# A change to a kernel

A Trainium2 kernel in raw Bass. Each change is traced through the code before it is run; then its result is given, and at the end why.

## The inputs

From the reference program:

~~~python
kernel_name = 'mk_adaln_d1_jaxref_r8_4af303'
_drawn_inputs = setup_inputs
def setup_inputs(seed: int=0):
    np.random.seed(seed)
    _w = jnp.asarray
    def _L0_attn_setup():
        import jax, jax.numpy as jnp
        import numpy as np
        D = 128
        H = 16
        HD = D // H
        EPS = 1e-06
        def _rmsnorm(x, w):
            xf = x.astype(jnp.float32)
            var = jnp.mean(xf * xf, axis=-1, keepdims=True)
            return (w * (xf * jax.lax.rsqrt(var + EPS))).astype(x.dtype)
        key = jax.random.key(seed)
        ks = jax.random.split(key, 10)
        B, N = (2, 256)
        s = 0.02
        return {'x': jax.random.normal(ks[0], (B, N, D), jnp.float32), 'Wq': jax.random.normal(ks[1], (D, D + H), jnp.float32) * s, 'bq': jnp.zeros((D + H,), jnp.float32), 'Wk': jax.random.normal(ks[2], (D, D), jnp.float32) * s, 'bk': jnp.zeros((D,), jnp.float32), 'Wv': jax.random.normal(ks[3], (D, D), jnp.float32) * s, 'bv': jnp.zeros((D,), jnp.float32), 'Wo': jax.random.normal(ks[4], (D, D), jnp.float32) * s, 'bo': jnp.zeros((D,), jnp.float32), 'qn_w': jnp.ones((HD,), jnp.float32), 'kn_w': jnp.ones((HD,), jnp.float32)}
    _L0_attn_in = _L0_attn_setup()
    def _L0_ffn_setup():
        import jax, jax.numpy as jnp
        import numpy as np
        TOP_K = 2
        key = jax.random.key(seed)
        k1, k2, k3 = jax.random.split(key, 3)
        B, S, H, E, D = (4, 128, 128, 32, 128)
        x = jax.random.normal(k1, (B, S, H), dtype=jnp.float32)
        router_w = jax.random.normal(k2, (E, H), dtype=jnp.float32) * (1.0 / np.sqrt(H))
        bound = float(np.sqrt(6.0 / ((1.0 + 0.01 ** 2) * H)))
        expert_weights = jax.random.uniform(k3, (E, H, D), dtype=jnp.float32, minval=-bound, maxval=bound)
        return {'x': x, 'router_w': router_w, 'expert_weights': expert_weights}
    _L0_ffn_in = _L0_ffn_setup()
    _L0_c = _w((lambda *s: np.random.randn(*s).astype(np.float32) * 0.05)(32, 128))
    _L0_wmod = _w((lambda *s: np.random.randn(*s).astype(np.float32) * 0.05)(128, 6 * 128) * 128 ** (-0.5))
    _d = {'L0_attn_x': _L0_attn_in['x'], 'L0_attn_Wq': _L0_attn_in['Wq'], 'L0_attn_bq': _L0_attn_in['bq'], 'L0_attn_Wk': _L0_attn_in['Wk'], 'L0_attn_bk': _L0_attn_in['bk'], 'L0_attn_Wv': _L0_attn_in['Wv'], 'L0_attn_bv': _L0_attn_in['bv'], 'L0_attn_Wo': _L0_attn_in['Wo'], 'L0_attn_bo': _L0_attn_in['bo'], 'L0_attn_qn_w': _L0_attn_in['qn_w'], 'L0_attn_kn_w': _L0_attn_in['kn_w'], 'L0_ffn_router_w': _L0_ffn_in['router_w'], 'L0_ffn_expert_weights': _L0_ffn_in['expert_weights'], 'L0_c': _L0_c, 'L0_wmod': _L0_wmod}
    _x0 = _d['L0_attn_x']
    _d['L0_attn_x'] = jax.random.normal(jax.random.fold_in(jax.random.key(seed), 1), (32, 256, 128), dtype=_x0.dtype)
    del _x0
    return _d
def setup_inputs(seed=0):
    import zlib
    import numpy as np
    out = dict(_drawn_inputs(seed))
    spreads = {'L0_attn_bq': (0.0, 0.8),
     'L0_attn_bk': (0.0, 2.0),
     'L0_attn_bv': (0.0, 0.8),
     'L0_attn_bo': (0.0, 0.3),
     'L0_attn_qn_w': (1.0, 0.6),
     'L0_attn_kn_w': (1.0, 0.6)}
    factors = {'L0_attn_Wq': 8.0, 'L0_attn_Wk': 8.0, 'L0_attn_Wv': 8.0, 'L0_attn_Wo': 8.0}
    for name, (base, spread) in spreads.items():
        noise = np.random.default_rng([zlib.crc32(name.encode()), seed]).standard_normal(out[name].shape)
        drawn = base * np.exp(spread * noise) if base else spread * noise
        out[name] = jnp.asarray(drawn.astype(out[name].dtype))
    for name, factor in factors.items():
        out[name] = (out[name] * factor).astype(out[name].dtype)
    return out
~~~

## The kernel

This version passes the check below. Parts that the changes do not touch are left out, as marked.

~~~python
import numpy as np
import concourse.bass as bass
import concourse.mybir as mybir
F32 = mybir.dt.float32
BF16 = mybir.dt.bfloat16
I32 = mybir.dt.int32
U32 = mybir.dt.uint32
ALU = mybir.AluOpType
ACT = mybir.ActivationFunctionType
AX = mybir.AxisListType
P = 128
NB, NT = 32, 256
TB = NT // P
H, HD = 16, 8
E, TOPK = 32, 2
# ... lines 16 to 24 left out
MAX_UNITS = (TOPK * TOK + E * (UR - 1)) // UR
# ... lines 26 to 29 left out
LEAST = TOPK * TOK // UR
# ... lines 31 to 44 left out
def build(nc, x, Wq, bq, Wk, bk, Wv, bv, Wo, bo, qn_w, kn_w, router_w, expert_w, c_in, wmod, out):
    from contextlib import ExitStack
    ctx = ExitStack()
    def sb(name, shape, dt=F32):
        return ctx.enter_context(nc.sbuf_tensor(name, shape, dt))
# ... lines 50 to 55 left out
    with ctx:
# ... lines 57 to 117 left out
        qn = sb("qn", [P, TB, 2 * P])
        parts = sb("parts", [P, 2, 3, NT], BF16)
        rest = sb("rest", [P, 2, NT])
        q_aug = [sb(f"q_aug{i}", [P, H, NT], BF16) for i in range(2)]
        k_aug = [sb(f"k_aug{i}", [P, H, NT], BF16) for i in range(2)]
        negmax = sb("negmax", [P, TB, H])
        msplit = sb("msplit", [P, TB, 2, H])
        mlead = sb("mlead", [P, TB, H], BF16)
        mrows = sb("mrows", [2 * H, NT], BF16)
        v_aug = [sb(f"v_aug{i}", [P, TB, H, VW]) for i in range(2)]
        eg = sb("eg", [P, 2, TB, H])
        pr = sb("pr", [P, PR, TB, NT])
        oT = sb("oT", [P, GROUPS, NT])
        den = sb("den", [P, TB, H])
        fac = sb("fac", [P, TB, H])
        on = sb("on", [P, TB, P])
        onT = sb("onT", [P, NT])
        x_o = sb("x_o", [P, 2, TB, P])
        mod_o = sb("mod_o", [P, 2, 4, P])
        xga = sb("xga", [P, TB, P])
        x1 = sb("x1", [P, 2, TB, P])
        xh2 = sb("xh2", [P, TB, P])
        h2a = sb("h2a", [P, TB, P])
        h2 = sb("h2", [P, 2, TB, P])
        h2T = sb("h2T", [P, NT])
        lg = sb("lg", [P, TB, E])
        top = sb("top", [P, TB, 8])
        topi = sb("topi", [P, TB, 8], U32)
        dlg = sb("dlg", [P, TB, E + TOPK])
        elg = sb("elg", [P, TB, E + TOPK])
        esum = sb("esum", [P, TB])
        rsum = sb("rsum", [P, TB])
        oh = sb("oh", [P, TOPK, TB, E])
        mask = sb("mask", [P, TB, E], BF16)
        carry = sb("carry", [P, E])
        rk = sb("rk", [P, TB, E])
        ohr = sb("ohr", [P, TOPK, TB, E])
        slot = sb("slot", [P, 2, TOPK * TB], U32)
        slot_all = sb("slot_all", [P, NB * TOPK * TB])
        idx_all = sb("idx_all", [P, NB * TOPK * TB])
        p_all = sb("p_all", [P, NB * TOPK * TB])
        ucount = sb("ucount", [P, E], I32)
        nunit = sb("nunit", [P, E])
        uend = sb("uend", [P, E])
        ubeg = sb("ubeg", [P, E])
        ufirst = sb("ufirst", [P, E])
        uge = sb("uge", [P, E])
        uin = sb("uin", [P, E])
        usel = sb("usel", [P, 2, E])
        ucol = sb("ucol", [P, 2])
        table = sb("table", [P, 2 * P], I32)
        xs_sb = [sb(f"xs{i}", [P, TG, P]) for i in range(XB)]
        xsT = [sb(f"xsT{i}", [P, TG * P]) for i in range(XB)]
        ys_sb = [sb(f"ys{i}", [P, TG, P]) for i in range(2)]
        NPAIR = NB * TOPK * TB
        CH = 32
        ohd = sb("ohd", [P, CH, E])
        ohd2 = sb("ohd2", [P, CH, E])
        dsl = sb("dsl", [P, NPAIR])
        gidx_f = sb("gidx_f", [P, NPAIR])
        gidx = sb("gidx", [P, NPAIR], I32)
        gi = sb("gi", [P, 2, TOPK * TB], U32)
# ... lines 180 to 186 stand in the diff
        st_ps = [ps(f"st_ps{i}", [P, TB, NT]) for i in range(3)]
        mx_ps = [ps(f"mx_ps{i}", [P, TB, NT]) for i in range(2)]
        o_ps = ps("o_ps", [P, 512])
        misc = [ps(f"misc{i}", [P, 512]) for i in range(2)]
        in_bank = [t[:].rearrange("p a b -> p (a b)") for t in st_ps] + [o_ps[:]]
        out_bank = [t[:].rearrange("p a b -> p (a b)") for t in mx_ps] + [t[:] for t in misc]
        loads, w_ld = sem("loads"), sem("w_ld")
        c_ld, wm_ld = sem("c_ld"), sem("wm_ld")
        aug_z, ones_ld = sem("aug_z"), sem("ones_ld")
        we_ld = sem("we_ld")
        perm = sem("perm")
        gp_const = sem("gp_const")
        dve_const = sem("dve_const")
        s_exp = sem("s_exp")
        s_e1 = sem("s_e1")
        s_sc = sem("s_sc")
        cT_ps, cT_done, mod_ps, mod_sb, rwT_ps, rwT_done, saT_ps, saT_d, caT_d, bias_ps, bias_sb, bias_st = (
            sem(n) for n in ("cT_ps", "cT_done", "mod_ps", "mod_sb", "rwT_ps", "rwT_done", "saT_ps", "saT_d", "caT_d", "bias_ps",
                             "bias_sb", "bias_st"))
        clamp = sem("clamp")
        mod_st = sem("mod_st")
        xp_ld = [sem(f"xp_ld{i}") for i in range(2)]
        bp_ld = [sem(f"bp_ld{i}") for i in range(2)]
        xo_ld = [sem(f"xo_ld{i}") for i in range(2)]
        st_d, mv_d, lnv_d, y_d, n1_d, n1b_d, rstd_d, shift_d, xh1_d, wqb_d = (
            sem(n) for n in ("st_d", "mv_d", "lnv_d", "y_d", "n1_d", "n1b_d", "rstd_d", "shift_d", "xh1_d", "wqb_d"))
        hT_ps, hT_d, qkv_ps, qkv_d = (sem(n) for n in ("hT_ps", "hT_d", "qkv_ps", "qkv_d"))
        sq_d, ss_d, lnm_d, r0_d, n2_d, n2b_d, rr_d, qn_d = (
            sem(n) for n in ("sq_d", "ss_d", "lnm_d", "r0_d", "n2_d", "n2b_d", "rr_d", "qn_d"))
        qkT_ps, hi_d, rest_d, mid_d, lo_d = (sem(n) for n in ("qkT_ps", "hi_d", "rest_d", "mid_d", "lo_d"))
        parts_st = sem("parts_st")
        aug_ld = [[sem(f"aug_ld{i}{j}") for j in range(2)] for i in range(2)]
        mps_r, mx_d = sem("mps_r"), sem("mx_d")
        mlead_d, mwide_d, msplit_d, mT_ps, mrows_d = (sem(n) for n in ("mlead_d", "mwide_d", "msplit_d", "mT_ps", "mrows_d"))
        mrow_ld = sem("mrow_ld")
        v_d, eg_d = sem("v_d"), sem("eg_d")
        st_r, exp_d = sem("st_r"), sem("exp_d")
        pv_d, oT_d = sem("pv_d"), sem("oT_d")
        o2_ps, den_d, fac_d, on_d = sem("o2_ps"), sem("den_d"), sem("fac_d"), sem("on_d")
        onT_ps, onT_d, wo_ps, xga_d, wob_d, x1_done = (
            sem(n) for n in ("onT_ps", "onT_d", "wo_ps", "xga_d", "wob_d", "x1_done"))
        x1_st = [sem(f"x1_st{i}") for i in range(2)]
        xh2_d, h2a_d, h2_d = (sem(n) for n in ("xh2_d", "h2a_d", "h2_d"))
        h2T_ps, h2T_d, lg_ps, lg_d, top_d, topi_d, dlg_d, elg_d, esum_d, rsum_d, p_d, idxa_d, oh_d, mask_d = (
            sem(n) for n in ("h2T_ps", "h2T_d", "lg_ps", "lg_d", "top_d", "topi_d", "dlg_d", "elg_d", "esum_d",
                             "rsum_d", "p_d", "idxa_d", "oh_d", "mask_d"))
        rank_ps, rk_d, carry_d, ohr_d, slot_d, slota_d = (
            sem(n) for n in ("rank_ps", "rk_d", "carry_d", "ohr_d", "slot_d", "slota_d"))
        scat = [sem(f"scat{i}") for i in range(2)]
        tab = sem("tab")
        tab_ps, table_d, lead_st = (sem(n) for n in ("tab_ps", "table_d", "lead_st"))
        xs_ld = [sem(f"xs_ld{i}") for i in range(XB)]
        xsT_ps, xsT_d, ye_ps, ye_d = sem("xsT_ps"), sem("xsT_d"), sem("ye_ps"), sem("ye_d")
        ys_st = [sem(f"ys_st{i}") for i in range(2)]
        look = sem("look")
        gidx_d, gi_d = sem("gidx_d"), sem("gi_d")
        yg_ld = [sem(f"yg_ld{i}") for i in range(2)]
        f_ld = [sem(f"f_ld{i}") for i in range(2)]
        yw_d, yc_d, yb_d, of_d = sem("yw_d"), sem("yc_d"), sem("yb_d"), sem("of_d")
        out_st = [sem(f"out_st{i}") for i in range(2)]
        def score_bank(b, h):
            return (h + b.par) % 3
        def score_bank_read(b, h):
            return -2 if b.par or h > 1 else -1
        def wait(eng, s, n):
            if isinstance(n, int) and n <= 0:
                return
            eng.wait_ge(s, n)
# ... lines 255 to 303 left out
        def group_rows(engine, n, lo, most):
            start = n * (UG * XB) + lo
            cols = table[0:1, start:start + UG * XB] if isinstance(start, int) else table[0:1, bass.ds(start, UG * XB)]
            return nc.values_load_multi_w_load_instructions(cols, engines=[engine], min_val=0, max_val=most,
                                                            skip_runtime_bounds_check_because="the table holds rows and columns of whole units only")[1]
        def load_group(eng, rows, i):
            for k in range(UG):
                eng.dma_start(xs_sb[i][:, k * TB:(k + 1) * TB, :],
                              xs_d[bass.ds(rows[i * UG + k], UR), :].rearrange("(p k) f -> p k f", k=TB)).then_inc(xs_ld[i], 16)
        def rows_complete(eng):
            for i in range(2):
                eng.wait_ge(scat[i], 16 * TOPK * TB * NB // 2)
# ... lines 316 to 319 left out
        def _(sp):
# ... lines 321 to 328 left out
            def load_x(dst, s, b):
                sp.dma_start(dst, x[b].rearrange("(p t) f -> p t f", t=TB) if isinstance(b, int)
                             else x[bass.ds(b, 1)].rearrange("o (p t) f -> (o p) t f", t=TB)).then_inc(s, 16)
            def mod_rows(dst, s, b, lo, n):
                row = mod_d[b, lo * P:(lo + n) * P] if isinstance(b, int) else \
                    mod_d[bass.ds(b, 1), lo * P:(lo + n) * P].rearrange("o f -> (o f)")
# ... lines 335 to 340 left out
            def load_bias(b):
# ... lines 342 to 344 left out
                row = bias_d[b.n] if isinstance(b.n, int) else bias_d[bass.ds(b.n, 1)].rearrange("o f -> (o f)")
# ... lines 346 to 354 left out
            def store_x1(b):
                wait(sp, x1_done, b.n + 1)
                dst = x1_d[b.n] if isinstance(b.n, int) else x1_d[bass.ds(b.n, 1)].rearrange("o t f -> (o t) f")
                sp.dma_start(dst.rearrange("(p t) f -> p t f", t=TB), x1[:, b.par]).then_inc(x1_st[b.par], 16)
            @of_batch
            def store_parts(b):
# ... lines 361 to 366 left out
                for a, n in enumerate(TERMS):
                    sp.dma_start(q_d[b.par, row:row + n].rearrange("a p t -> p a t"),
                                 parts[:, 0, a:a + 1, :].broadcast_to([P, n, NT])).then_inc(parts_st, 16)
# ... lines 370 to 416 left out
            def final_loads(b, nth, par):
                wait(sp, of_d, b - 1)
                src = x1_d[b] if isinstance(b, int) else x1_d[bass.ds(b, 1)].rearrange("o t f -> (o t) f")
                sp.dma_start(x1_f[:, par], src.rearrange("(p t) f -> p t f", t=TB)).then_inc(f_ld[par], 16)
                mod_rows(gb_f[:, par], f_ld[par], b, GB, 1)
            def final_store(b, par):
                wait(sp, of_d, b + 1)
                dst = out[b] if isinstance(b, int) else out[bass.ds(b, 1)].rearrange("o t f -> (o t) f")
# ... lines 425 to 436 left out
        def _(gp):
# ... lines 438 to 444 left out
            for dst, pattern, mult in (
                (iota_e, [[1, E]], 0), (iota_p, [[1, 1]], 1), (iota_c, [[P, E]], 0), (pad_row, [[1, 1]], REGION), (past_pad, [[1, 1]], UR - REGION), (unit0, [[REGION // UR, E]], 0), (carry, [[REGION, E]], 0),
            ):
                base = {"pad_row": -LEAST * REGION, "past_pad": LEAST * REGION, "unit0": 1, "carry": UR}.get(dst.name, 0)
                nc.gpsimd.iota(dst[:], pattern=pattern, base=base, channel_multiplier=mult,
# ... lines 450 to 466 left out
            def scale_wqkv(b):
# ... lines 468 to 472 left out
                nc.gpsimd.tensor_tensor(wq_b[:, b.par], wqkv[:], caT[:, bass.ds(b.n, 1)].broadcast_to([P, QKVG]),
                                        ALU.mult).then_inc(wqb_d, 1)
# ... lines 475 to 478 left out
            def norm_qk(b, t):
# ... lines 480 to 482 left out
                nc.gpsimd.tensor_tensor(
                    qn[:, t].rearrange("p (k d h) -> p k d h", k=2, h=H),
                    qkvg[:, b.par, t, 0:2 * P].rearrange("p (k d h) -> p k d h", k=2, h=H),
                    rr[:, t * 2 * H:(t + 1) * 2 * H].rearrange("p (k h) -> p k h", h=H).unsqueeze(2).broadcast_to(
                        [P, 2, HD, H]), ALU.mult).then_inc(qn_d, 1)
# ... lines 488 to 510 left out
            def x_plus_bias(b):
# ... lines 512 to 514 left out
                nc.gpsimd.tensor_tensor(xga[:], x_o[:, b.par], mod_o[:, b.par, 1:2, :].broadcast_to([P, TB, P]),
                                        ALU.add).then_inc(xga_d, 1)
            @of_batch
            def scale_wo(b):
# ... lines 519 to 521 left out
                nc.gpsimd.tensor_tensor(wo_b[:, b.par], wo[:], mod_o[:, b.par, 0, :], ALU.mult).then_inc(wob_d, 1)
            @of_batch
            def scale_ln2(b):
# ... lines 525 to 527 left out
                nc.gpsimd.tensor_tensor(h2a[:], xh2[:], mod_o[:, b.par, 3:4, :].broadcast_to([P, TB, P]),
                                        ALU.mult).then_inc(h2a_d, 1)
            @of_batch
            def shift_ln2(b):
# ... lines 532 to 534 left out
                nc.gpsimd.tensor_tensor(h2[:, b.par], h2a[:], mod_o[:, b.par, 2:3, :].broadcast_to([P, TB, P]),
                                        ALU.add).then_inc(h2_d, 1)
            @of_batch
            def less_largest(b):
# ... lines 539 to 541 left out
                nc.gpsimd.tensor_tensor(dlg[:, :, 0:E], lg[:], top[:, :, 0:1].broadcast_to([P, TB, E]), ALU.subtract).then_inc(dlg_d, 1)
                nc.gpsimd.tensor_tensor(dlg[:, :, E:E + TOPK], top[:, :, 0:TOPK], top[:, :, 0:1].broadcast_to([P, TB, TOPK]),
                                ALU.subtract).then_inc(dlg_d, 1)
            @of_batch
            def chosen(b):
# ... lines 547 to 549 left out
                nc.gpsimd.tensor_tensor(mask[:], oh[:, 0], oh[:, 1], ALU.add).then_inc(mask_d, 1)
            @of_batch
            def chosen_ranks(b):
                wait(gp, rk_d, b.n + 1)
                wait(gp, oh_d, b.n + 1)
                wait(gp, slot_d, b.n)
                gp.nop(nofuse=True)
                nc.gpsimd.tensor_tensor(ohr[:].rearrange("p j t e -> p j (t e)"), oh[:].rearrange("p j t e -> p j (t e)"),
                                rk[:].rearrange("p t e -> p (t e)").unsqueeze(1).broadcast_to([P, TOPK, TB * E]),
                                ALU.mult).then_inc(ohr_d, 1)
            @of_batch
            def keep_index(b):
                wait(gp, topi_d, b.n + 1)
                gp.nop(nofuse=True)
                nc.gpsimd.tensor_copy(idx_all[:, bass.ts(b.n, TOPK * TB)].rearrange("p (j t) -> p j t", t=TB),
                                      topi[:, :, 0:TOPK].rearrange("p t j -> p j t")).then_inc(idxa_d, 1)
            @of_batch
            def keep_weights(b):
                wait(gp, rsum_d, b.n + 1)
                gp.nop(nofuse=True)
                nc.gpsimd.tensor_tensor(p_all[:, bass.ts(b.n, TOPK * TB)].rearrange("p (j t) -> p j t", t=TB),
                                        elg[:, :, E:E + TOPK].rearrange("p t j -> p j t"),
                                        rsum[:].unsqueeze(1).broadcast_to([P, TOPK, TB]), ALU.mult).then_inc(p_d, 1)
            @of_batch
            def keep_slot(b):
                wait(gp, slot_d, b.n + 1)
                gp.nop(nofuse=True)
                nc.gpsimd.tensor_copy(slot_all[:, bass.ts(b.n, TOPK * TB)], slot[:, b.par]).then_inc(slota_d, 1)
            @of_batch
            def scatter(b, k):
                wait(gp, slot_d, b.n + 1)
                gp.nop(nofuse=True)
                nc.gpsimd.indirect_dma_start(xs_d, bass.IndirectOffsetOnAxis(ap=slot[:, b.par, k:k + 1], axis=0),
                                             h2[:, b.par, k % TB, :], None).then_inc(scat[b.par], 16)
            def step(ahead, b0, b1, b2, b3, b4, b5, b6, b7, b8):
                if b7 is not None and not (isinstance(b7.n, int) and b7.n == NB - 1):
                    scatter(b7, 3)
                copy_v(b2)
                x_plus_bias(b4)
                scale_wo(b4)
                low_part(b1)
                keep_slot(b7)
                scale_wqkv(b0)
                chosen(b6)
                scale_ln2(b5)
                keep_index(b6)
                chosen_ranks(b6)
                shift_ln2(b5)
                max_lead(b2)
                max_lead_wide(b2)
                max_rest(b2)
                scatter(b6, 0)
                scatter(b6, 1)
                keep_weights(b8)
                scatter(b6, 2)
                if b6 is not None and isinstance(b6.n, int) and b6.n == NB - 1:
                    scatter(b6, 3)
                less_largest(b6)
                norm_qk(b0, 0)
                norm_qk(b0, 1)
            run(gp, step)
            for i in range(2):
# ... lines 612 to 618 stand in the diff
                        yg[:, par, k, :], None, ys_d,
                        bass.IndirectOffsetOnAxis(ap=gi[:, par, k:k + 1], axis=0)).then_inc(yg_ld[par], 16)
            gathers(0, 0)
            gathers(1, 1)
            with gp.Fori(1, NB // 2) as n:
                for par in range(2):
                    gathers(n * 2 + par, par)
        @block.scalar
        def _(act):
            act.preload_act_table_set("natural_log_exp_and_others")
            act.wait_ge(c_ld, 16)
            nc.scalar.activation(sc[:], c_sb[:], ACT.Exp, scale=-1.0).then_inc(s_exp, 1)
            for dst, src in (
                (wqkv[:, 2 * P:3 * P], Wv), (wqkv[:, 3 * P:QKVG], Wq[:, P:P + H]),
                (bqkv[:, 2 * P:3 * P], bv.partition_broadcast(NB)), (bqkv[:, 3 * P:QKVG], bq[P:P + H].partition_broadcast(NB)),
            ):
                act.dma_start(dst, src).then_inc(w_ld, 16)
            for dst, src in ((rw[:], router_w), (wo[:], Wo), (bo_b[:], bo.partition_broadcast(NB))):
                act.dma_start(dst, src).then_inc(loads, 16)
            for k, w in enumerate((qn_w, kn_w)):
                act.dma_start(w_col[:, k:k + 1], w.unsqueeze(1).unsqueeze(2).broadcast_to([HD, H, 1])).then_inc(loads, 16)
            act.wait_ge(cT_ps, 1)
            nc.scalar.activation(cT[:], misc[0][:, 0:NB], ACT.Copy).then_inc(cT_done, 1)
            act.wait_ge(dve_const, 2)
            def zero_leads(e, n):
                leads = xs_d.rearrange("(e r) f -> e r f", r=REGION)[e:e + n, 0:UR, :]
                act.dma_start(leads.rearrange("e (p k) f -> p e (k f)", p=P),
                              zeros[:].rearrange("p (e c) -> p e c", e=LEAD_EARLY)[:, 0:n, :]).then_inc(lead_st, 16)
            def log_var(n, src, scale, eps_col, ready, tmp, tmp_d):
                wait(act, ready, n + 1)
                nc.scalar.activation(tmp, src, ACT.Ln, bias=eps[:, eps_col:eps_col + 1], scale=scale).then_inc(tmp_d, 1)
            def rsqrt_seed(n, tmp, tmp_d, dst, dst_d):
                wait(act, tmp_d, n + 1)
                nc.scalar.activation(dst, tmp, ACT.Exp, scale=-0.5).then_inc(dst_d, 1)
            def normalise(src, lo, dst, dst_d):
                for t in range(TB):
                    ins = nc.scalar.activation(dst[:, t], src[:, t], ACT.Identity, scale=rstd[:, lo + t:lo + t + 1],
                                               bias=shift[:, lo + t:lo + t + 1])
                ins.then_inc(dst_d, 1)
            @of_norms
            def norms_log(k, part, ahead, b4):
                log_var(k, mv[:, part, 1], 1.0, 0, mv_d, lnv[:, part], lnv_d)
            @of_norms
            def norms_seed(k, part, ahead, b4):
                rsqrt_seed(k, lnv[:, part], lnv_d, y[:, part], y_d)
            @of_batch
            def ln1_normalise(b):
                wait(act, shift_d, b.n + 1)
                wait(act, hT_ps, b.n)
                normalise(x_p[:, b.par], 0, xh1, xh1_d)
            @of_batch
            def h1_transposed(b):
                wait(act, hT_ps, b.n + 1)
                wait(act, qkv_ps, TB * b.n)
                nc.scalar.activation(hT[:], misc[BANK["hT"]][:, 0:NT], ACT.Copy).then_inc(hT_d, 1)
            @of_batch
            def squares(b):
                wait(act, qkv_d, TB * (b.n + 1))
                wait(act, ss_d, b.n)
                nc.scalar.activation(sq[:], qkvg[:, b.par, :, 0:2 * P], ACT.Square).then_inc(sq_d, 1)
            @of_batch
            def rms_log(b):
# ... lines 681 to 702 left out
            def gate_exp(b):
                wait(act, qkv_d, TB * (b.n + 1))
                wait(act, den_d, TB * (b.n - 1))
# ... lines 706 to 807 left out
        def _(dve):
# ... lines 809 to 812 left out
            v.tensor_scalar(sgn[:], sc[:], 1.0, None, ALU.add).then_inc(s_e1, 1)
            dve.wait_ge(s_e1, 1)
            v.reciprocal(mag[:], sgn[:]).then_inc(s_e1, 1)
            dve.wait_ge(s_e1, 2)
            v.tensor_tensor(sc[:], c_sb[:], mag[:], ALU.mult).then_inc(s_sc, 1)
            def newton_a(n, y, half, y_d, t1, t1_d):
                wait(dve, y_d, n + 1)
                v.scalar_tensor_tensor(t1, y, half, y, ALU.mult, ALU.mult).then_inc(t1_d, 1)
            def newton_b(n, var, eps_v, t1, t1_d, t2, t2_d):
                wait(dve, t1_d, n + 1)
                v.scalar_tensor_tensor(t2, var, eps_v, t1, ALU.add, ALU.mult).then_inc(t2_d, 1)
            def newton_c(n, y, t2, t2_d, dst, dst_d):
                wait(dve, t2_d, n + 1)
                v.scalar_tensor_tensor(dst, t2, 1.5, y, ALU.add, ALU.mult).then_inc(dst_d, 1)
# ... lines 827 to 858 left out
            def norms_shift(k, part, ahead, b4):
                wait(dve, rstd_d, k + 1)
                v.scalar_tensor_tensor(shift[:, part], mv[:, part, 0], -1.0, rstd[:, part], ALU.mult, ALU.mult).then_inc(shift_d, 1)
# ... lines 862 to 875 left out
            v.tensor_tensor(bias[:], st_ps[0][0:NB].rearrange("p a b -> p (a b)")[:, 0:QKVG], bqkv[:], ALU.add).then_inc(bias_sb, 1)
            dve.wait_ge(mod_ps, 1)
            v.tensor_copy(mod[:, GA * P:GABO * P], o_ps[0:NB, 0:P]).then_inc(clamp, 1)
            v.tensor_copy(mod[:, SB * P:MODS * P], o_ps[0:NB, P:4 * P]).then_inc(clamp, 1)
            dve.wait_ge(clamp, 2)
            k = 2
            for col in (CB,):
                m = mod[:, col * P:(col + 1) * P]
                v.tensor_scalar(m, m, 1.0, None, ALU.add).then_inc(mod_sb, 1)
            for col in (GA, GB):
                m = mod[:, col * P:(col + 1) * P]
                for ins in (
                    lambda: v.tensor_scalar(sgn[:], m, 0.0, 2.0, ALU.is_ge, ALU.mult),
                    lambda: v.scalar_tensor_tensor(mag[:], m, -1.0, m, ALU.mult, ALU.max),
                    lambda: v.tensor_scalar(mag[:], mag[:], 0.25, None, ALU.max),
                    lambda: v.scalar_tensor_tensor(m, sgn[:], -1.0, mag[:], ALU.add, ALU.mult),
                ):
                    ins().then_inc(clamp, 1)
                    k += 1
                    dve.wait_ge(clamp, k)
            dve.wait_ge(loads, 16 * 5)
            v.tensor_tensor(mod[:, GABO * P:SB * P], mod[:, GA * P:GABO * P], bo_b[0:NB, :], ALU.mult).then_inc(mod_sb, 1)
            v.memset(zeros[:], 0.0).then_inc(dve_const, 1)
            @of_batch
            def qkv_out(b, t):
                wait(dve, v_d, b.n - 1)
                wait(dve, eg_d, b.n - 1)
                wait(dve, qn_d, TB * (b.n - 1))
                wait(dve, bp_ld[b.par], 16 * (b.nth + 1))
                wait(dve, qkv_ps, TB * b.n + t + 1)
                v.tensor_tensor(qkvg[:, b.par, t], misc[BANK[f"qkv{t}"]][:, 0:QKVG], bias_p[:, b.par], ALU.add).then_inc(qkv_d, 1)
            @of_batch
            def square_sums(b):
                wait(dve, sq_d, b.n + 1)
                v.tensor_reduce(ss[:].rearrange("p (k h) -> p k h", h=H),
                                sq[:].rearrange("p t (k d h) -> p (t k) h d", k=2, h=H), AX.X, ALU.add).then_inc(ss_d, 1)
            @of_batch
            def rms_newton_a(b):
                newton_a(b.n, r0[:], -0.5 / HD, r0_d, n2[:], n2_d)
            @of_batch
            def rms_newton_b(b):
                newton_b(b.n, ss[:], RMS_EPS * HD, n2[:], n2_d, n2b[:], n2b_d)
            @of_batch
            def rms_newton_c(b):
                wait(dve, qn_d, TB * b.n)
                newton_c(b.n, r0[:], n2b[:], n2b_d, rr[:], rr_d)
            @of_batch
            def rest_part(b):
                wait(dve, hi_d, 2 * (b.n + 1))
                wait(dve, lo_d, b.n)
                for k in range(2):
                    ins = v.scalar_tensor_tensor(rest[:, k], misc[BANK["qkT"]][:, k * NT:(k + 1) * NT], w_col[:, k:k + 1],
                                                 parts[:, k, 0], ALU.mult, ALU.subtract)
                ins.then_inc(rest_d, 1)
            @of_batch
            def max_head(b, h):
                wait(dve, mps_r, H * b.n + h + 1)
                if h == 0:
                    wait(dve, msplit_d, b.n)
                v.tensor_reduce(negmax[:, :, h], mx_ps[h % 2][:], AX.X, ALU.max, negate=True).then_inc(mx_d, 1)
            def heads_out(qc):
                return misc[BANK[f"o2{qc}"]][:].rearrange("p (h w) -> p h w", w=VW)
            @of_batch
            def denominator(b, qc):
                wait(dve, eg_d, b.n + 1)
                wait(dve, o2_ps, TB * b.n + qc + 1)
# ... lines 942 to 953 stand in the diff
            @of_batch
            def residual(b):
                wait(dve, xga_d, b.n + 1)
                wait(dve, xh2_d, b.n - 1)
                wait(dve, x1_st[b.par], 16 * b.nth)
                wait(dve, wo_ps, b.n + 1)
                v.tensor_tensor(x1[:, b.par], misc[BANK["wo"]][:, 0:NT].rearrange("p (t f) -> p t f", f=P), xga[:],
                                ALU.add).then_inc(x1_done, 1)
            @of_batch
            def logits_out(b):
                wait(dve, lg_ps, b.n + 1)
                wait(dve, dlg_d, 2 * b.n)
                v.tensor_copy(lg[:].rearrange("p t e -> p (t e)"), misc[BANK["lg"]][:, 0:TB * E]).then_inc(lg_d, 1)
            @of_batch
            def top_logits(b):
                wait(dve, lg_d, b.n + 1)
                dve.nop(nofuse=True)
                for t in range(TB):
                    ins = v.max(top[:, t], lg[:, t])
                ins.then_inc(top_d, 1)
            @of_batch
            def top_experts(b):
                wait(dve, top_d, b.n + 1)
                wait(dve, idxa_d, b.n)
                dve.nop(nofuse=True)
                for t in range(TB):
                    ins = v.max_index(topi[:, t], top[:, t], lg[:, t])
                ins.then_inc(topi_d, 1)
            @of_batch
            def one_hot(b):
                wait(dve, topi_d, b.n + 1)
                wait(dve, mask_d, b.n)
                wait(dve, ohr_d, b.n)
                v.tensor_tensor(oh[:], iota_e[:].unsqueeze(1).unsqueeze(1).broadcast_to([P, TOPK, TB, E]),
                                topi[:, :, 0:TOPK].rearrange("p t j -> p j t").unsqueeze(3).broadcast_to([P, TOPK, TB, E]),
                                ALU.is_equal).then_inc(oh_d, 1)
            @of_batch
            def router_sum(b):
                wait(dve, elg_d, b.n + 1)
                v.tensor_reduce(esum[:], elg[:, :, 0:E], AX.X, ALU.add).then_inc(esum_d, 1)
            @of_batch
            def router_inverse(b):
                wait(dve, esum_d, b.n + 1)
                wait(dve, p_d, b.n)
                v.reciprocal(rsum[:], esum[:]).then_inc(rsum_d, 1)
            @of_batch
            def ranks(b):
                wait(dve, rank_ps, b.n + 1)
                wait(dve, ohr_d, b.n)
                wait(dve, carry_d, b.n)
                v.tensor_tensor(rk[:], misc[BANK["rank"]][:, 0:TB * E].rearrange("p (t e) -> p t e", e=E),
                                carry[:].unsqueeze(1).broadcast_to([P, TB, E]), ALU.add).then_inc(rk_d, 1)
            @of_batch
            def add_counts(b):
                wait(dve, rk_d, b.n + 1)
                v.tensor_tensor(carry[:], misc[BANK["rank"]][:, TB * E:(TB + 1) * E], carry[:], ALU.add).then_inc(carry_d, 1)
            @of_batch
            def slot_number(b):
                wait(dve, ohr_d, b.n + 1)
                wait(dve, slota_d, b.n - 1)
                wait(dve, scat[b.par], 64 * b.nth)
                with nc.allow_low_precision(reason="slot numbers are whole and below 2**24"):
                    v.tensor_reduce(slot[:, b.par].rearrange("p (j t) -> p j t", t=TB), ohr[:], AX.X, ALU.add).then_inc(slot_d, 1)
            steps = [0]
            def chained(ins, s=tab, n=steps):
                ins.then_inc(s, 1)
                n[0] += 1
                dve.wait_ge(s, n[0])
            def unit_tables():
                dve.wait_ge(gp_const, 11)
                dve.wait_ge(carry_d, NB)
                chained(v.tensor_scalar(ucount[:], carry[:], 1.0 / UR, 0.5 - 0.5 / UR, ALU.mult, ALU.add))
                chained(v.tensor_tensor(nunit[:], ucount[:], unit0[:], ALU.subtract))
                chained(v.tensor_tensor_scan(uend[:], ones_f[:, 0:E], nunit[:], 0.0, ALU.mult, ALU.add))
                chained(v.tensor_tensor(ubeg[:], uend[:], nunit[:], ALU.subtract))
                chained(v.scalar_tensor_tensor(ufirst[:], uend[:], -float(UR), carry[:], ALU.mult, ALU.add))
                chained(v.tensor_scalar(uge[:], ubeg[:], iota_p[:, 0:1], None, ALU.is_le))
                chained(v.scalar_tensor_tensor(uin[:], uend[:], iota_p[:, 0:1], uge[:], ALU.is_gt, ALU.mult))
                v.scalar_tensor_tensor(usel[:, 0], ufirst[:], past_pad[:, 0:1], uin[:], ALU.add, ALU.mult)
                chained(v.tensor_tensor(usel[:, 1], iota_c[:], uin[:], ALU.mult))
                chained(v.tensor_reduce(ucol[:], usel[:], AX.X, ALU.add))
                chained(v.tensor_tensor(ucol[:, 0:1], ucol[:, 0:1], pad_row[:], ALU.add))
                assert steps[0] == TABLE_STEPS
            def step(ahead, b0, b1, b2, b3, b4, b5, b6, b7, b8):
                max_head(b2, 4)
                top_logits(b6)
                max_head(b2, 5)
                max_head(b2, 6)
                rest_part(b1)
                max_head(b2, 7)
                denominator(b4, 0)
# ... lines 1045 to 1054 stand in the diff
                max_head(b2, 11)
                max_head(b2, 12)
                max_head(b2, 13)
                ranks(b6)
                max_head(b2, 14)
                add_counts(b6)
                max_head(b2, 15)
                residual(b4)
                router_sum(b8)
                qkv_out(b0, 0)
                router_inverse(b8)
                slot_number(b6)
                if b6 is not None and isinstance(b6.n, int) and b6.n == NB - 1:
                    unit_tables()
                qkv_out(b0, 1)
                norms_stats(ahead, b4)
                norms_aggregate(ahead, b4)
                square_sums(b0)
                max_head(b1, 0)
                max_head(b1, 1)
                rms_newton_a(b0)
                norms_newton_a(ahead, b4)
                rms_newton_b(b0)
                norms_newton_b(ahead, b4)
                norms_newton_c(ahead, b4)
                rms_newton_c(b0)
                norms_shift(ahead, b4)
                max_head(b1, 2)
                max_head(b1, 3)
                logits_out(b5)
            run(dve, step)
            dve.wait_ge(tab_ps, 1)
            v.tensor_copy(table[0:1, :], o_ps[0:1, 0:2 * P]).then_inc(table_d, 1)
            nlook = [0]
            def rows_out(g, i):
                wait(dve, xsT_ps, g + 1)
                wait(dve, ye_ps, g - (XB - 1))
                v.tensor_copy(xsT[i][:], in_bank[i]).then_inc(xsT_d, 1)
            dve.wait_ge(slota_d, NB)
            dve.wait_ge(idxa_d, NB)
            dve.wait_ge(p_d, NB)
            def look_up(k):
                c, part = divmod(k, 3)
                pairs = slice(c * CH, (c + 1) * CH)
                if c == NPAIR // CH:
                    chained(v.tensor_tensor(gidx_f[:], slot_all[:], dsl[:], ALU.subtract), look, nlook)
                elif part == 0:
                    chained(v.tensor_tensor(ohd[:], iota_e[:].unsqueeze(1).broadcast_to([P, CH, E]),
                                            idx_all[:, pairs].unsqueeze(2).broadcast_to([P, CH, E]), ALU.is_equal), look, nlook)
                elif part == 1:
                    chained(v.tensor_tensor(ohd2[:], ohd[:], ufirst[:].unsqueeze(1).broadcast_to([P, CH, E]), ALU.mult), look, nlook)
                else:
                    chained(v.tensor_reduce(dsl[:, pairs], ohd2[:], AX.X, ALU.add), look, nlook)
            for g in range(GROUPS_E):
                rows_out(g, g % XB)
                k = g - GROUPS_E // 2
                if 0 <= k <= 3 * NPAIR // CH:
                    look_up(k)
            def gather_rows(b, par, first):
                if not first:
                    dve.wait_ge(yg_ld[par], 64 * (b // 2) if isinstance(b, int) else b)
                v.tensor_copy(gi[:, par], gidx_f[:, bass.ts(b, TOPK * TB)]).then_inc(gi_d, 1)
# ... lines 1117 to 1130 stand in the diff
                v.tensor_tensor(of[:, par], yb[:], x1_f[:, par], ALU.add).then_inc(of_d, 1)
            v.tensor_copy(gi[:, 0], gidx_f[:, 0:TOPK * TB]).then_inc(gi_d, 1)
            v.tensor_copy(gi[:, 1], gidx_f[:, TOPK * TB:2 * TOPK * TB]).then_inc(gi_d, 1)
            def combine_and_next(b, nth, par, more):
                combine(b, nth, par)
                if more:
                    v.tensor_copy(gi[:, par], gidx_f[:, bass.ts(b + 2, TOPK * TB)]).then_inc(gi_d, 1)
            for par in range(2):
                combine_and_next(par, 0, par, True)
            with dve.Fori(1, NB // 2 - 1) as n:
                for par in range(2):
                    combine_and_next(n * 2 + par, n, par, True)
            for par in range(2):
                combine_and_next(NB - 2 + par, NB // 2 - 1, par, False)
        @block.tensor
        def _(pe):
            t_ = nc.tensor
            pe.wait_ge(gp_const, 4)
            pe.wait_ge(s_sc, 1)
            t_.transpose(misc[0][:, 0:NB], sc[:], ident[0:NB, 0:NB]).then_inc(cT_ps, 1)
            pe.wait_ge(cT_done, 1)
            pe.wait_ge(wm_ld, 16)
            for k in range(2):
                last = t_.matmul(misc[1][:, k * NB:(k + 1) * NB], wm[:, k * P:(k + 1) * P], cT[:], start=True, stop=True)
            last.then_inc(saT_ps, 1)
            t_.matmul(o_ps[0:NB, :], cT[:], wm[:, 2 * P:6 * P], start=True, stop=True).then_inc(mod_ps, 1)
            pe.wait_ge(perm, 4)
            pe.wait_ge(saT_d, 1)
            t_.matmul(st_ps[0][0:NB].rearrange("p a b -> p (a b)")[:, 0:QKVG], saT[:], wqkv[:], start=True, stop=True).then_inc(bias_ps, 1)
            pe.wait_ge(loads, 16 * 5)
            t_.transpose(misc[0][:, 0:E], rw[:], ident[0:E, 0:E]).then_inc(rwT_ps, 1)
            free = [(rwT_done, 1), (caT_d, 1)]
            def emptied(item, b):
                return {
                    "hT": (hT_d, b.n + 1), "qkv0": (qkv_d, TB * b.n + 1), "qkv1": (qkv_d, TB * b.n + 2),
                    "qkT": (rest_d, b.n + 1), "mT": (mrows_d, b.n + 1), "o20": (on_d, TB * b.n + 1), "o21": (on_d, TB * b.n + 2),
                    "onT": (onT_d, b.n + 1), "wo": (x1_done, b.n + 1), "h2T": (h2T_d, b.n + 1), "lg": (lg_d, b.n + 1),
                    "rank": (carry_d, b.n + 1),
                }[item]
            def take(item, b):
                bank = BANK[item]
                if free[bank] is not None:
                    wait(pe, *free[bank])
                free[bank] = emptied(item, b)
                return misc[bank]
            @of_batch
            def transpose_h1(b):
                wait(pe, xh1_d, b.n + 1)
                bank = take("hT", b)
                for t in range(TB):
                    last = t_.transpose(bank[:, t * P:(t + 1) * P], xh1[:, t], ident[:])
                last.then_inc(hT_ps, 1)
            transpose_h1(Batch(0, 0, 0))
            @of_batch
            def project(b, t):
                wait(pe, hT_d, b.n + 1)
                wait(pe, wqb_d, b.n + 1)
                bank = take(f"qkv{t}", b)
                t_.matmul(bank[:, 0:QKVG], hT[:, t * P:(t + 1) * P], wq_b[:, b.par], start=True, stop=True).then_inc(qkv_ps, 1)
            @of_batch
            def transpose_qk(b):
                wait(pe, qn_d, TB * (b.n + 1))
# ... lines 1193 to 1198 left out
            def scores_q(b, h):
# ... lines 1200 to 1203 left out
                for qc in range(TB):
                    last = t_.matmul(mx_ps[h % 2][:, qc], q_aug[b.par][0:MROW, h, qc * P:(qc + 1) * P],
# ... lines 1206 to 1208 left out
            def transpose_max(b):
                wait(pe, msplit_d, b.n + 1)
                bank = take("mT", b)
                for qc in range(TB):
                    last = t_.transpose(bank[0:2 * H, qc * P:(qc + 1) * P], msplit[:, qc].rearrange("p a h -> p (a h)"), ident[:])
# ... lines 1214 to 1242 left out
            def transpose_out(b, qc):
                wait(pe, oT_d, GROUPS * (b.n + 1))
                bank = take(f"o2{qc}", b)
                for g in range(GROUPS):
                    last = t_.transpose(bank[:, g * P:(g + 1) * P], oT[:, g, qc * P:(qc + 1) * P], ident[:])
                last.then_inc(o2_ps, 1)
            @of_batch
            def transpose_on(b):
                wait(pe, on_d, TB * (b.n + 1))
                bank = take("onT", b)
                for qc in range(TB):
                    last = t_.transpose(bank[:, qc * P:(qc + 1) * P], on[:, qc], ident[:])
                last.then_inc(onT_ps, 1)
            @of_batch
            def project_out(b):
# ... lines 1258 to 1260 left out
                for qc in range(TB):
                    last = t_.matmul(bank[:, qc * P:(qc + 1) * P], onT[:, qc * P:(qc + 1) * P], wo_b[:, b.par], start=True, stop=True)
# ... lines 1263 to 1354 left out
            def expert_out(g, cols, i):
# ... lines 1356 to 1358 left out
                for k in range(TG):
                    last = t_.matmul(out_bank[i][:, k * P:(k + 1) * P], xsT[i][:, k * P:(k + 1) * P],
                                     we[:, bass.ds(cols[i * UG + k // TB], P)], start=True, stop=True)
# ... lines 1362 to 1394 left out
~~~

## The check

Each version is built for the chip and then run in the instruction-level simulator with its race detector on. The run must end, and the outputs must be finite and agree with the reference within bounds. A version can fail by a data race, a semaphore race, a deadlock, NaN or inf, wrong values, a read of memory that it has not written, or a refusal by the build. The simulator fills memory that was never written with NaN and refuses most reads of bytes that still belong to an earlier tile.

## Change 1, to the kernel above

~~~diff
--- before.py
+++ after.py
@@ -180,7 +180,7 @@
         yg = sb("yg", [P, 2, TOPK * TB, P])
         x1_f = sb("x1_f", [P, 2, TB, P])
         gb_f = sb("gb_f", [P, 2, P])
-        yw = sb("yw", [P, TB, P])
+        yw = sb("yw", [P, TOPK * TB, P])
         yc = sb("yc", [P, TB, P])
         yb = sb("yb", [P, TB, P])
         of = sb("of", [P, 2, TB, P])
@@ -612,7 +612,7 @@
                 gp.wait_ge(ys_st[i], 16 * GROUPS_E // 2)
             def gathers(b, par):
                 wait(gp, gi_d, b + 1)
-                wait(gp, yc_d, TB * (b - 1))
+                wait(gp, yw_d, b - 1)
                 gp.nop(nofuse=True)
                 for k in range(TOPK * TB):
                     nc.gpsimd.indirect_dma_start(
@@ -942,12 +942,12 @@
                 v.scalar_tensor_tensor(den[:, qc], eg[:, b.par, qc], 1.0, heads_out(qc)[:, :, HD], ALU.add,
                                        ALU.mult).then_inc(den_d, 1)
             @of_batch
-            def factor(b, qc):
-                wait(dve, den_d, TB * b.n + qc + 1)
-                v.reciprocal(fac[:, qc], den[:, qc]).then_inc(fac_d, 1)
+            def factor(b):
+                wait(dve, den_d, TB * (b.n + 1))
+                v.reciprocal(fac[:], den[:]).then_inc(fac_d, 1)
             @of_batch
             def gated_out(b, qc):
-                wait(dve, fac_d, TB * b.n + qc + 1)
+                wait(dve, fac_d, b.n + 1)
                 wait(dve, onT_ps, b.n)
                 v.tensor_tensor(on[:, qc].rearrange("p (h d) -> p h d", d=HD), heads_out(qc)[:, :, 0:HD],
                                 fac[:, qc].unsqueeze(2).broadcast_to([P, H, HD]), ALU.mult).then_inc(on_d, 1)
@@ -1045,10 +1045,9 @@
                 max_head(b2, 8)
                 top_experts(b6)
                 denominator(b4, 1)
-                factor(b4, 0)
                 max_head(b2, 9)
                 max_head(b2, 10)
-                factor(b4, 1)
+                factor(b4)
                 gated_out(b4, 0)
                 gated_out(b4, 1)
                 one_hot(b6)
@@ -1117,14 +1116,11 @@
             def combine(b, nth, par):
                 wait(dve, yg_ld[par], 64 * (nth + 1))
                 wait(dve, f_ld[par], 32 * (nth + 1))
-                for t in range(TB):
-                    v.tensor_scalar(yw[:, t], yg[:, par, t], p_all[:, bass.ds(b * (TOPK * TB) + t, 1)], None,
-                                    ALU.mult).then_inc(yw_d, 1)
-                for t in range(TB):
-                    wait(dve, yw_d, TB * b + t + 1)
-                    v.scalar_tensor_tensor(yc[:, t], yg[:, par, TB + t], p_all[:, bass.ds(b * (TOPK * TB) + TB + t, 1)],
-                                           yw[:, t], ALU.mult, ALU.add).then_inc(yc_d, 1)
-                wait(dve, yc_d, TB * (b + 1))
+                pairs = p_all[:, bass.ds(b * (TOPK * TB), TOPK * TB)]
+                v.tensor_tensor(yw[:], yg[:, par], pairs.unsqueeze(2).broadcast_to([P, TOPK * TB, P]), ALU.mult).then_inc(yw_d, 1)
+                wait(dve, yw_d, b + 1)
+                v.tensor_tensor(yc[:], yw[:, 0:TB], yw[:, TB:TOPK * TB], ALU.add).then_inc(yc_d, 1)
+                wait(dve, yc_d, b + 1)
                 v.tensor_tensor(yb[:], yc[:], gb_f[:, par].unsqueeze(1).broadcast_to([P, TB, P]), ALU.mult).then_inc(yb_d, 1)
                 wait(dve, yb_d, b + 1)
                 wait(dve, out_st[par], 16 * nth)
~~~

### Trace

1. The diff in order.
 - `yw` goes from `[P, TB, P]` to `[P, TOPK * TB, P]` (F32, 1024 to 2048 bytes per partition).
 - `gathers` on gp replaces the wait on `yc_d` at `TB * (b - 1)` by `yw_d` at `b - 1`. It guards `yg[:, par]`.
 - `factor(b, qc)` becomes `factor(b)`: one reciprocal of `den[:]` into `fac[:]`, waiting `den_d` at `TB * (b.n + 1)`, with `fac_d` +1 per batch.
 - `gated_out` waits `fac_d` at `b.n + 1`.
 - In `step`, `factor(b4, 0)` goes and `factor(b4, 1)` becomes `factor(b4)`.
 - `combine` turns two `tensor_scalar` and two `scalar_tensor_tensor` into one product `yw` and one sum `yc`. `yw_d` and `yc_d` now rise 1 per batch.

2. Space. The growth is 1024 bytes per partition. Allocations in lines 57 to 117 are left out, so the total cannot be formed. The Trainium skill's SBUF page gives about 208 KiB usable per partition. Large printed items are `q_aug` and `k_aug`, each 2 × 16 × 256 × 2 = 16384 bytes, and `ohd` and `ohd2` at 4096 each. Nothing printed comes near the limit.

3. Does `factor(b)` read both halves of `den` after they are written? Batch 0: `denominator(b4, 0)` brings `den_d` to 1, `denominator(b4, 1)` to 2, and the wait is 2 × (0 + 1) = 2. Batch 15: wait 32, reached by the second denominator of that batch. Batch 31: wait 64. Both denominators stand before `factor(b4)` in `step`, so the wait is satisfied by work already issued on the same queue and cannot hang. `den` and `fac` are both `[P, TB, H]`, F32 in SBUF, so the whole-tensor reciprocal has matching shapes.

4. Does `gated_out` see the right `fac`? Batch 0 raises `fac_d` to 1, and both `gated_out(0)` and `gated_out(1)` wait 1. Batch 31 waits 32. The old threshold 2b + qc + 1 would have been unreachable at one increment per batch, but it is replaced. Every printed wait on `fac_d` is in `gated_out`; the left-out lines cannot be checked.

5. Overwrites in the next batch. `denominator(b+1, 0)` writes `den[:, 0]` after the `fac_d` wait at b + 1 in `gated_out(b)`, so the reciprocal has finished reading. `factor(b+1)` overwrites `fac` while `gated_out(b)` might read it? `denominator(b+1, 0)` must first see `o2_ps` at 2(b+1) + 1. That comes from PE's `transpose_out`, whose `take` waits on earlier bank users. For bank `o20` the new transposes overwrite the bank `gated_out` read, whose release is `on_d` 2b + 1; `o21` is released by `on_d` 2b + 2. In addition `transpose_on(b)` waits `on_d` at TB(b+1), and `residual(b4)` waits `wo_ps` at b + 1, which follows that chain through `xga`, `onT` and the projection. The DVE therefore passes `residual(b)` only after both `gated_out(b)` completed, and `factor(b+1)` is a step later.

6. Can moving the first half's factor later create a cycle? The old order was den0, den1, fac0, maxima 9 and 10, fac1, gated 0, gated 1. The first bank was released only by `gated_out(b4, 0)`, after both factors. Its position has not moved, and `den_d` increments stay at TB per batch. `gate_exp` waits `den_d` at `TB * (b.n - 1)`, and its meaning is unchanged. PE and ACT see the same increments in the same DVE positions. No cycle appears.

7. Layout in `combine`. `keep_weights` stores `p_all` in "p (j t)" order, four columns per batch: j0t0, j0t1, j1t0, j1t1. `slot[:, b.par]` is also "(j t)", and `keep_slot` copies it to `slot_all`, whence `gidx_f` and `gi`. `gathers` puts column k in `yg[:, par, k, :]`. Thus `pairs` column k matches `yg` row k. For batch 5 the columns are 20 to 23 in both versions, the old one reading 20 + t and 22 + t. `yw[:, 0:TB]` holds choice 0 and `yw[:, TB:TOPK * TB]` choice 1. Their sum over `[P, 2, P]` fills `yc[:]`, the same value up to rounding.

8. Operand legality. `yg[:, par]` is `[P, 4, P]`; `pairs` is `[P, 4]`, unsqueezed to `[P, 4, 1]` and broadcast to `[P, 4, P]`; `yw[:]` is `[P, 4, P]`. All are F32 SBUF tensors starting at partition 0, so the two inputs share a quadrant. A runtime offset on DVE in this form already appears as `gidx_f[:, bass.ts(b, TOPK * TB)]`, and runtime slices are combined with rearrange on the `p_all` output in `keep_weights`. The free step of 0 on a read is a normal broadcast, as `gb_f` has. No low-precision output is involved.

9. `p_all` is written by gp, and the DVE executes `dve.wait_ge(p_d, NB)` before the final phase. All 128 columns exist before the first product.

10. Counts in `combine`. Batch 0: the product makes `yw_d` 1, wait 1; the sum makes `yc_d` 1, wait 1. Batch 16: both reach 17, waits 17. Batch 31: both 32, waits 32. The waits also close same-engine read-after-write, which the DRAIN alone does not cover. `yw` of b+1 is written after `yc_d` b+1 was awaited, so the sum finished reading. `yc` of b+1 is written after `yb_d` b+1 was awaited. `yb` of b+1 follows an awaited `yw_d` from a product issued after `of` of b, on a queue that is strict FIFO for VectorE; the same span held waits on `yw_d` earlier.

11. Is `yg[:, par]` free when gp refills it? `gathers(b)` waits `yw_d` at b − 1. Batches 0 and 1 give −1 and 0, skipped by `wait`, and these are first fills of the two slots. Batch 2 waits 1, reached when the product of batch 0 completes. Batch 17 waits 16, the completion of batch 15's product, same parity. Batch 31 waits 30, batch 29's product. Is the sum still a reader of `yg`? No: it reads only `yw`. The earlier release is therefore sound.

12. `gi` and load semaphores. `gi_d` is 2 after the two initial copies, and the copy for b + 2 makes it b + 3, which `gathers(b + 2)` awaits. That copy follows `combine(b)`, whose wait on `yg_ld[par]` at 64(nth + 1) shows all four gathers finished with `gi`. For batch 2 the next increments of `yg_ld[0]` start only after the DVE passed its wait at 64, so no two batches mix in one wait.

13. `final_loads` waits `of_d` at b − 1, and `of_d` still rises once per batch; `out_st` waits are unchanged. Any user of `yc_d` in left-out lines is not visible; the printed ones are all updated.

14. Weighing. No fault was found. The riskiest new access is the gather into `yg[:, par]` released by `yw_d` instead of `yc_d`, closed by `wait(gp, yw_d, b - 1)` together with the sum reading only `yw`. The forecast is that the version ends with matching values.

Verdict before the run: it passes the check (chance of passing: 95 in 100).

### Result

The version passed the check. It also gave the right result on a Trainium2 chip.

## Why change 1 passed

A near version deadlocked:

~~~text
DeadlockException: Deadlock detected!
simulate(): machine quiescent with 5 timeline(s) still parked — deadlock:
  Core 0: PL waits for DVE, DVE waits for PL.
  The program has branches, so an instruction said to be still to come may never run.
  Core 0: PL is stuck at I-2219 (EventSemaphore, just before kernel.py:618): yc_d (Sem238) is 3 and must be >= 4. DVE I-6401 (TensorTensor, kernel.py:1122) adds 1 on each pass of its loop, and DVE is stuck in that loop at I-6419; 3 more instructions would add to it.
[cut]
~~~

From that version to this one:

~~~diff
--- before.py
+++ after.py
@@ -613,5 +613,5 @@
             def gathers(b, par):
                 wait(gp, gi_d, b + 1)
-                wait(gp, yc_d, TB * (b - 1))
+                wait(gp, yw_d, b - 1)
                 gp.nop(nofuse=True)
                 for k in range(TOPK * TB):
~~~

The change drops the increments of `yc_d` and `yw_d` from `TB` = 2 per batch to 1 per batch, so every threshold on them must be rescaled. The easiest one to miss stands on another engine, in `gathers`. The passing version has `wait(gp, yw_d, b - 1)`. For batch 3 it asks for 2, which the products of batches 0 and 1 supply. Batch 1 was the last reader of `yg[:, 1]`, because the new sum reads only `yw`.

The near version keeps `wait(gp, yc_d, TB * (b - 1))`. Batch 2 asks for 2, which `combine` of batches 0 and 1 reaches. Batch 3 asks for 2 × 2 = 4, but batches 0 to 2 give only 3. The fourth increment is in `combine` of batch 3, behind `wait(dve, yg_ld[par], 64 * (nth + 1))`, that is 128 on `yg_ld[1]`, and only the gathers of batch 3 can supply it.

The message prints exactly this on the Pool side: `yc_d` "is 3 and must be >= 4". The part of it shown says that DVE waits for PL but does not name DVE's semaphore, so that this is `yg_ld[1]` is read from the code. The deciding rule comes from the code: a threshold must be reachable from increments that do not depend on the waiter's own work behind that wait.

The trace in hindsight. The forecast was right. Step 11 decided it: thresholds 1, 16 and 30 for batches 2, 17 and 31 recount correctly, and each names the product that last read the slot.

Step 4 says the old threshold "would have been unreachable": for batch 0, `qc` 0 it is 1 and reachable; the first unreachable one is 2, at `qc` 1.

Step 5 says the `wo_ps` chain runs "through `xga`": `xga_d` comes from `x_plus_bias`, which reads only `x_o` and `mod_o`, and is a separate wait.

Step 5's projection link rests partly on left-out lines, as do step 2's space total and the search for other users in steps 4 and 13. The pass settles the space doubt and, for the checker, those users. The trace did not work out that the old `yc_d` threshold would hang at batch 3.

To carry over. When merging instructions reduces a semaphore's increments per batch, recompute every wait on it, on other engines too, for the first batches that reuse a slot. Check both that the count is reachable without the waiter's own work behind that wait and that it still covers the slot's last reader.
